# A change to a kernel

A Trainium2 kernel in raw Bass. Each change is traced through the code before it is run; then its result is given, and at the end why.

## The inputs

From the reference program:

~~~python
kernel_name = 'mk_cond_resid_d4_seqx_r8_183e9a'
~~~

The reference program's inputs, by name, type and shape:

~~~text
x: float32 [8, 128, 512]
itok_Bx16_0_63: int32 [8, 16]
itok_B_207_1644: int32 [8]
itok_B_0_4: int32 [8]
itok_B_0_7: int32 [8]
itok_B_2_6: int32 [8]
L0_cond_Wq: float32 [4096, 512]
L0_cond_Wk: float32 [1024, 512]
L0_cond_Wv: float32 [1024, 512]
L0_cond_Wo: float32 [512, 4096]
L0_cond_q_norm_w: float32 [128]
L0_cond_k_norm_w: float32 [128]
L0_cond_k_cache: float32 [64, 32, 8, 128]
L0_cond_v_cache: float32 [64, 32, 8, 128]
L1_cond_weight: float32 [512, 512]
L1_cond_lora_A: float32 [5, 512, 32]
L1_cond_lora_B_w: float32 [512, 32]
L2_cond_W: float32 [512, 512]
L2_cond_Wr: float32 [8, 512]
L2_cond_A: float32 [8, 16, 512]
L2_cond_B: float32 [8, 512, 16]
L3_cond_W_gate: float32 [1376, 512]
L3_cond_W_up: float32 [1376, 512]
L3_cond_W_down: float32 [512, 1376]
L3_cond_A_gate: float32 [1, 16, 16, 512]
L3_cond_B_gate: float32 [1, 16, 1376, 16]
L3_cond_A_up: float32 [1, 16, 16, 512]
L3_cond_B_up: float32 [1, 16, 1376, 16]
L3_cond_A_down: float32 [1, 16, 16, 1376]
L3_cond_B_down: float32 [1, 16, 512, 16]
~~~

## The kernel

This version passes the check below. Parts that the changes do not touch are left out, as marked.

~~~python
from contextlib import ExitStack
import numpy as np
import concourse.bass as bass
from concourse import mybir
F32 = mybir.dt.float32
F32R = mybir.dt.float32r
I32 = mybir.dt.int32
ALU = mybir.AluOpType
ACT = mybir.ActivationFunctionType
P = 128
B, S, HID = 8, 128, 512
D, HQ, HK = 128, 32, 8
REP = HQ // HK
# ... lines 14 to 17 left out
HALF = KEYS // 2
DC = HID // P
NT = HK * B
GW = (REP * DC + 2 * DC + REP * DC) * P
PIECES = 8
PW = GW // PIECES
WKV = REP * DC * P
WWO = WKV + 2 * DC * P
QKV_PIECES = -(-WWO // PW)
# ... lines 27 to 35 left out
BR = B * R3
# ... lines 37 to 39 left out
HB = B // 2
HT = HB * S
FW = (DC + 1) * P * 2 + HID + P
GU, DN = slice(0, 1280), slice(1280, 1920)
# ... lines 44 to 46 left out
def build(nc, t, out):
    ctx = ExitStack()
    with ctx:
        def sb(name, shape, dt=F32, where=ctx):
            return where.enter_context(nc.sbuf_tensor(name, shape, dt))
        def sem(name):
            return ctx.enter_context(nc.semaphore(name))
        ident = sb("ident", [P, P])
        spare = sb("spare", [P, 16])
        acc = sb("acc", [P, B, HID])
        banks = ctx.enter_context(nc.psum_tensor("banks", [P, 8, 512], F32))
        score_ps = [banks[:, 0:2, :], banks[:, 2:4, :]]
        pt_ps = banks[:, 4:6, :].rearrange("p a n -> p (a n)")[:, 0:KEYS]
        q_ps = banks[:, 6, :]
        misc_ps = banks[:, 7, :]
        kt_ps = banks[:, 0:2, :].rearrange("p a n -> p (a n)")[:, 0:KEYS]
# ... lines 63 to 102 left out
        w2_pair = sb("w2_pair", [P, 2, DC, HID], F32R)
        d_b = sb("d_b", [P, HID])
        b1_raw = sb("b1_raw", [P, HID])
        w1_pair = sb("w1_pair", [P, 2, DC, HID], F32R)
        a1_pair = sb("a1_pair", [P, 2, DC, P], F32R)
        gu_b = sb("gu_b", [P, 2, FP])
        d_a = sb("d_a", [P, FT, BR])
# ... lines 110 to 115 stand in the diff
        ra_pair = sb("ra_pair", [P, 2, DC, E + ER], F32R, where=mix)
        b2_raw = sb("b2_raw", [P, HID], where=mix)
        b2_pair = sb("b2_pair", [P, 2, HID], F32R, where=mix)
# ... lines 119 to 122 left out
        x2t_pair = sb("x2t_pair", [P, 2, DC, P], F32R, where=mix)
# ... lines 124 to 130 left out
        lbias = sb("lbias", [P, B, E], where=mix)
# ... lines 132 to 136 left out
        expl = sb("expl", [P, E], where=mix)
        gate = sb("gate", [P, E], where=mix)
        gsum = sb("gsum", [P, 1], where=mix)
# ... lines 140 to 150 stand in the diff
        act_pair = [sb(f"act_pair{i}", [P, 2, HT], F32R) for i in range(2)]
        ffn_bank = [banks[:, j, :] for j in range(HB)]
        t_ps, g_ps, u_ps, tg_ps = (banks[:, j, :] for j in range(4, 8))
        s_const = sem("s_const")
        s_trig = sem("s_trig")
        s_acc0 = sem("s_acc0")
# ... lines 157 to 160 left out
        w_hi, w_lo = sem("w_hi"), sem("w_lo")
# ... lines 162 to 199 left out
        w1_hi, w1_lo, w2_hi, w2_lo = sem("w1_hi"), sem("w1_lo"), sem("w2_hi"), sem("w2_lo")
# ... lines 201 to 203 left out
        lang_done, lbias_done = sem("lang_done"), sem("lbias_done")
# ... lines 205 to 209 left out
        gates = sem("gates")
# ... lines 211 to 215 left out
        x3_done, x3t_done, x3t_hi, x3t_lo = sem("x3_done"), sem("x3t_done"), sem("x3t_hi"), sem("x3t_lo")
        s_gu = [sem(f"s_gu{i}") for i in range(2)]
        s_dn = [sem(f"s_dn{i}") for i in range(2)]
        gu_hi, gu_lo = sem("gu_hi"), sem("gu_lo")
        dn_hi, dn_lo = sem("dn_hi"), sem("dn_lo")
        ga_got, ga_hi, ga_lo = sem("ga_got"), sem("ga_hi"), sem("ga_lo")
        db_hi, db_lo = sem("db_hi"), sem("db_lo")
        tg_done, tg_own, tg_hi, tg_lo = sem("tg_done"), sem("tg_own"), sem("tg_hi"), sem("tg_lo")
        g_done, u_done = sem("g_done"), sem("u_done")
# ... lines 225 to 227 left out
        td_own, td_hi, td_lo = sem("td_own"), sem("td_hi"), sem("td_lo")
        ffn_done, ffn_added = sem("ffn_done"), sem("ffn_added")
        block = ctx.enter_context(nc.Block())
        def product(e, dst, lhs, rhs, first, last):
            e.matmul(dst, lhs(0), rhs(0), start=first, stop=False)
            e.matmul(dst, lhs(0), rhs(1), start=False, stop=False)
            return e.matmul(dst, lhs(1), rhs(0), start=False, stop=last)
        def steps(e, step):
            step(0, 0)
            with e.Fori(0, (NT - PIECES - 2) // 2) as i:
                step(2 * i + 1, 1)
                step(2 * i + 2, 0)
            step(NT - PIECES - 1, 1)
            with e.Fori(0, (PIECES - 2) // 2) as i:
                step(2 * i + NT - PIECES, 0, w=False)
                step(2 * i + NT - PIECES + 1, 1, w=False)
            step(NT - 2, 0, x=False, w=False)
            step(NT - 1, 1, x=False, w=False, nxt=False)
        def tiles(e, half, step):
            odd = (half * FT) % 2
# ... lines 248 to 252 left out
        def settle(e, k):
            e.tensor_tensor(spare[:, k:k + 1], ident[:, 0:1], ident[:, 0:1], ALU.mult)
        @block.sync
        def _(sp):
            def load_x(n, par):
                sp.dma_start(x_raw[:, par, :], t["xT"][ds(n % B), :, :].rearrange("a p n -> p (a n)")).then_inc(s_xin[par], 16)
            def load_w(m, par):
                sp.dma_start(w_raw[:, par, :], t["w_att"][ds(m), :, :].rearrange("a p n -> p (a n)")).then_inc(s_win[par], 16)
            def load_kv(n, par, used=False):
                g, b = n // B, n % B
                _, pages = nc.values_load_multi_w_load_instructions(
                    t["pages"][ds(b), :], engines=[sp.engine], min_val=0, max_val=PAGES - 1,
                    skip_runtime_bounds_check_because="page numbers are below PAGES")
                if used:
                    sp.wait_ge(v_lo, n - 1)
                    sp.wait_ge(kt_done, n - 1)
                for j, page in enumerate(pages):
                    a = PSIZE * (j % 4)
                    sp.dma_start(kv_raw[a:a + PSIZE, par, j // 4, :],
                                 t["kv"][ds(g), ds(page), :, :].rearrange("g a s n -> s (g a n)")).then_inc(s_kvin[par], 16)
            load_x(0, 0)
            load_w(0, 0)
            load_w(1, 1)
# ... lines 276 to 278 left out
            _, lengths = nc.values_load_multi_w_load_instructions(
                t["seqlens"].unsqueeze(0), engines=[sp.engine], min_val=0, max_val=POS_END - 1,
                skip_runtime_bounds_check_because="cache lengths are below POS_END")
            for m in range(2, 4):
                sp.wait_ge(w_lo, m - 1)
                load_w(m, m % 2)
# ... lines 285 to 303 stand in the diff
                    load_w(n + 1 + PIECES, 1 - par)
                if x:
                    sp.wait_ge(x_lo, n + 2)
                    load_x(n + 3, 1 - par)
                load_kv(n + 2, par, True)
            last_w = NT - PIECES - 1
# ... lines 310 to 313 left out
            for n in range(last_w, NT - 2):
                step(n, n % 2, x=n + 3 < NT, w=False)
                if n == NT - PIECES + 1:
                    _, labels = nc.values_load_multi_w_load_instructions(
                        t["label"].unsqueeze(0), engines=[sp.engine], min_val=0, max_val=4,
                        skip_runtime_bounds_check_because="indices of block 1's LoRA are below 5")
                    sp.wait_ge(added, NT - PIECES)
# ... lines 321 to 325 left out
            _, loras = nc.values_load_multi_w_load_instructions(
                t["lora"].unsqueeze(0), engines=[sp.engine], min_val=0, max_val=15,
# ... lines 328 to 335 left out
            sp.dma_start(own_rows[:], t["own"]).then_inc(s_small, 16)
            for b in range(B):
                rows = slice(b * R3, (b + 1) * R3)
                for k in range(2):
                    sp.dma_start(gu_a[:, k, b, :], t["gu_a"][k, ds(loras[b]), :, :].rearrange("a p n -> p (a n)")).then_inc(s_ffs, 16)
                    sp.dma_start(gu_b[rows, k, :], t["gu_b"][k, ds(loras[b]), :, :].rearrange("a r n -> r (a n)")).then_inc(s_ffs, 16)
# ... lines 342 to 348 stand in the diff
                    sp.dma_start(raw[:, lo:hi], t["fw"][src, ds(ft), :, :].rearrange("a p n -> p (a n)")).then_inc(done, 16)
                if not (isinstance(m, int) and m < 2):
                    sp.wait_ge(gu_lo, m - 1)
                load(F_GATE, F_GATE_B, 0, s_gu[par])
                load(F_UP, F_UP_B, 1, s_gu[par])
                sp.dma_start(raw[:, F_GATE_B:F_GATE_B + P], gu_b[:, 0, ds(ft * P, P)]).then_inc(s_gu[par], 16)
                sp.dma_start(raw[:, F_UP_B:F_UP_B + P], gu_b[:, 1, ds(ft * P, P)]).then_inc(s_gu[par], 16)
                if not (isinstance(m, int) and m < 2):
# ... lines 357 to 363 stand in the diff
                tiles(sp, half, lambda ft, par: load_fw(half * FT + ft, ft, par))
            for b in range(B):
                sp.wait_ge(ffn_added, b + 1)
                sp.dma_start(out[b], acc[:, b, :]).then_inc(stored, 16)
            sp.wait_ge(stored, 16 * B)
        @block.gpsimd
        def _(pool):
# ... lines 371 to 374 left out
            def w_low(m, par):
                at = (m % (2 * PIECES)) * PW
                pool.wait_ge(w_hi, m + 1)
                pool.tensor_tensor(w_pair[:, 1, ds(at, PW)], w_raw[:, par, :],
                                   w_pair[:, 0, ds(at, PW)].bitcast(F32), ALU.subtract).then_inc(w_lo, 1)
# ... lines 380 to 397 left out
                h = D // 2
                pool.tensor_tensor(q_cos[:, :, 0:h], q_cos[:, :, 0:h], q_sin[:, :, h:D], ALU.add)
                pool.tensor_tensor(q_cos[:, :, h:D], q_cos[:, :, h:D], q_sin[:, :, 0:h], ALU.add).then_inc(q_rot, 1)
# ... lines 401 to 417 stand in the diff
                    q_norm(n + 1, 1 - par)
                if x:
                    x_low(n + 2, par)
                if w:
                    w_low(n + PIECES, par)
            steps(pool, step)
            pool.wait_ge(added, NT - PIECES)
# ... lines 425 to 432 left out
            def fw_low(m, par, cols, hi_sem, lo_sem):
                pool.wait_ge(hi_sem, m + 1)
                pool.tensor_tensor(fw_pair[par][:, 1, cols], fw_raw[par][:, cols], fw_pair[par][:, 0, cols].bitcast(F32),
                                   ALU.subtract).then_inc(lo_sem, 1)
            def ff_step(m, par):
                fw_low(m, par, GU, gu_hi, gu_lo)
                fw_low(m - 1, 1 - par, DN, dn_hi, dn_lo)
            fw_low(0, 0, GU, gu_hi, gu_lo)
            for half in range(2):
                if half:
                    ff_step(FT, FT % 2)
                tiles(pool, half, lambda ft, par: ff_step(half * FT + ft, par))
            fw_low(2 * FT - 1, 1, DN, dn_hi, dn_lo)
        @block.scalar
        def _(act):
            def copy_q(n):
                act.wait_ge(q_done, n + 1)
                if not (isinstance(n, int) and n == 0):
                    act.wait_ge(q_mul, 2 * n)
                act.activation(q_sb[:].rearrange("p h d -> p (h d)"), q_ps, ACT.Copy).then_inc(q_copied, 1)
            def square_q(n):
                act.wait_ge(q_copied, n + 1)
                for h in range(REP):
                    last = act.activation(q_ps[:, h * D:(h + 1) * D], q_sb[:, h, :], ACT.Square, accum_out=q_ss[:, h:h + 1])
                last.then_inc(q_sq, 1)
            def copy_kv(n, par):
                act.wait_ge(kvp_done, n + 1)
                if not (isinstance(n, int) and n < 2):
                    act.wait_ge(v_lo, n - 1)
                    act.wait_ge(kt_done, n - 1)
                act.activation(kv_raw[:, par, KC - 1, :], misc_ps[:, 0:2 * D], ACT.Copy).then_inc(kv_copied, 1)
                act.wait_ge(kv_copied, n + 1)
                act.activation(squares[:], kv_raw[:, par, KC - 1, 0:D], ACT.Square, accum_out=k_ss[:]).then_inc(k_sq, 1)
            def x_high(n, par):
                act.wait_ge(s_xin[par], 16 * (n // 2 + 1))
                if not (isinstance(n, int) and n < 2):
                    act.wait_ge(kvp_done, n - 1)
                act.activation(x_pair[par][:, 0], x_raw[:, par, :].rearrange("p (c n) -> p c n", c=DC),
                               ACT.Copy).then_inc(x_hi, 1)
            def v_high(n, par):
                act.wait_ge(s_kvin[par], 16 * NPP * (n // 2 + 1))
                if not (isinstance(n, int) and n < 2):
                    act.wait_ge(pv_done, n - 1)
                act.activation(v_pair[par][:, 0], kv_raw[:, par, :, D:2 * D], ACT.Copy).then_inc(v_hi, 1)
            def qt_high(n):
                act.wait_ge(qt_done, n + 1)
                act.activation(qt_pair[:, 0].rearrange("p h n -> p (h n)"), q_ps, ACT.Copy).then_inc(qt_hi, 1)
            def kt_high(n):
                act.wait_ge(kt_done, n + 1)
                act.activation(kt_pair[:, 0], kt_ps, ACT.Copy).then_inc(kt_hi, 1)
            def o_high(n):
                act.wait_ge(pv_done, n + 1)
                act.activation(o_pair[:, 0].rearrange("p h n -> p (h n)"), misc_ps, ACT.Copy).then_inc(o_hi, 1)
            def pt_high(n, h):
                act.wait_ge(t_done, REP * n + h + 1)
                act.activation(pt_pair[:, 0, h].rearrange("p c n -> p (c n)"), pt_ps, ACT.Copy).then_inc(pt_hi, 1)
# ... lines 489 to 493 left out
            def step(n, par, x=True, w=True, nxt=True):
                first = isinstance(n, int) and n == 0
# ... lines 496 to 498 left out
                if not first:
# ... lines 500 to 504 left out
                if nxt:
                    copy_q(n + 1)
                pt_high(n, 1)
                if nxt:
# ... lines 509 to 512 left out
                if nxt:
# ... lines 514 to 525 left out
            act.activation(w1_pair[:, 0].rearrange("p c n -> p (c n)"), w1_raw[:], ACT.Copy).then_inc(w1_hi, 1)
            o_high(NT - 1)
            def to_high(dst, src, done, count, hi_sem, scale=1.0):
                act.wait_ge(done, count)
                act.activation(dst, src, ACT.Copy, scale=scale).then_inc(hi_sem, 1)
            def x1t_high(b):
                to_high(x1t_pair[:, 0].rearrange("p c n -> p (c n)"), banks[:, 0, :], x1t_done, b + 1, x1t_hi)
            def x2t_high(b):
                to_high(x2t_pair[:, 0].rearrange("p c n -> p (c n)"), banks[:, 3, :], x2t_done, b + 1, x2t_hi)
            def low_high(b):
                to_high(low_pair[:, 0], banks[0:R1, 1, 0:P], low_done, b + 1, low_hi, LORA1_SCALE)
            def keep(x_sb, b, done, kept):
                to_high(acc[:, ds(b), :].rearrange("p b n -> p (b n)"), x_sb[:], done, b + 1, kept)
            def stage(b, nxt=True, after=True):
                act.wait_ge(gates, GSTEPS * b + 2)
                act.activation(expl[:], logits[:], ACT.Exp).then_inc(exp_done, 1)
                if nxt:
                    low_high(b + 1)
                    keep(x2_sb, b + 1, x2_done, x2_kept)
# ... lines 545 to 550 stand in the diff
                to_high(x3t_pair[:, 0, :, ds(b * S, S)], banks[:, 7, :].rearrange("p (c n) -> p c n", c=DC),
                        x3t_done, b + 1, x3t_hi)
            x1t_high(0)
            to_high(b1_pair[:, 0], b1_raw[0:R1], s_b1, 16, b1_hi)
            low_high(0)
            act.wait_ge(s_small, 16 * 6)
            act.activation(ra_pair[:, 0], ra_raw[:], ACT.Copy)
            act.activation(b2_pair[:, 0], b2_raw[:], ACT.Copy).then_inc(sm_hi, 1)
            to_high(w2_pair[:, 0].rearrange("p c n -> p (c n)"), w2_raw[:], s_w2, 16, w2_hi)
# ... lines 560 to 579 stand in the diff
                    act.wait_ge(down_done, m - 1)
                act.activation(fw_pair[par][:, 0, DN], fw_raw[par][:, DN], ACT.Copy).then_inc(dn_hi, 1)
            def swish(m, par):
# ... lines 583 to 596 stand in the diff
            lora_high(tg_pair[0], tg_own, 3, tg_hi)
            lora_high(td_pair, td_own, 1, td_hi)
            lora_high(tg_pair[1], tg_own, 4, tg_hi)
# ... lines 600 to 602 left out
            lora_high(td_pair, td_own, 2, td_hi)
        @block.vector
        def _(dve):
            def q_rope(n, k):
                if k == 0:
                    dve.wait_ge(q_copied, n + 1)
                    if not (isinstance(n, int) and n == 0):
                        dve.wait_ge(qt_done, n)
                dve.tensor_tensor((q_cos, q_sin)[k][:], q_sb[:], tabs[:, ds(n % B), k, :].broadcast_to([P, REP, D]),
                                  ALU.mult).then_inc(q_mul, 1)
            def k_rope(n, par):
                dve.wait_ge(k_rsd, n + 1)
                for k, dst in enumerate((k_cos, k_sin)):
                    dve.scalar_tensor_tensor(out=dst[:], in0=kv_raw[:, par, KC - 1, 0:D], scalar=k_rs[:, 0:1],
                                             in1=tabs[:, ds(n % B), 2 + k, :].rearrange("p a d -> p (a d)"),
                                             op0=ALU.mult, op1=ALU.mult).then_inc(k_mul, 1)
# ... lines 619 to 623 left out
            def low(hi_sem, count, pair, src, lo_sem):
                dve.wait_ge(hi_sem, count)
                dve.tensor_tensor(pair[1], src, pair[0].bitcast(F32), ALU.subtract).then_inc(lo_sem, 1)
            def qt_low(n):
                low(qt_hi, n + 1, [qt_pair[:, k].rearrange("p h n -> p (h n)") for k in range(2)], q_ps, qt_lo)
            def kt_low(n):
                low(kt_hi, n + 1, [kt_pair[:, k] for k in range(2)], kt_ps, kt_lo)
            def o_low(n):
                low(o_hi, n + 1, [o_pair[:, k].rearrange("p h n -> p (h n)") for k in range(2)], misc_ps, o_lo)
            def pt_low(n, h):
                low(pt_hi, REP * n + h + 1, [pt_pair[:, k, h].rearrange("p c n -> p (c n)") for k in range(2)],
                    pt_ps, pt_lo)
            def mask_max(n, par, h):
# ... lines 637 to 639 left out
                if not (isinstance(n, int) and n == 0):
# ... lines 641 to 649 left out
                dve.tensor_scalar(nbias[:, h:h + 1], smax[:, h:h + 1], q_rs[par][:, h:h + 1], -1.0,
                                  ALU.mult, ALU.mult).then_inc(biased, 1)
            def normalise(n, h):
# ... lines 653 to 655 left out
                dve.tensor_scalar(prob[:, h, :], prob[:, h, :], rsum[:, h:h + 1], None,
                                  ALU.mult).then_inc(normed, 1)
            def make_mask(n, par):
                if not (isinstance(n, int) and n < 2):
                    dve.wait_ge(masked, REP * (n - 1))
                dve.tensor_scalar(mask[:, par, 0:CACHE], iota[:], seq_f[:, ds(n % B)], NEG, ALU.is_ge,
                                  ALU.mult).then_inc(mask_done, 1)
            def w_high(m, par):
                dve.wait_ge(s_win[par], 16 * (m // 2 + 1))
                if not (isinstance(m, int) and m < PIECES):
                    dve.wait_ge(kvp_done, m - PIECES + 1)
                dve.tensor_scalar(w_pair[:, 0, ds((m % (2 * PIECES)) * PW, PW)], w_raw[:, par, :], 1.0, None,
                                  ALU.mult).then_inc(w_hi, 1)
            def add_attention(n):
# ... lines 670 to 676 stand in the diff
            cos, sin = trig[:, :, 0:h], trig[:, :, h:D]
            for k in range(2):
                scale = 1.0 if k == 0 else float(D) ** 0.5
                for j, (src, sign, tab) in enumerate(((cos, 1, 0), (cos, 1, 0), (sin, 1, 1), (sin, -1, 1))):
                    half = slice(h * (j % 2), h * (j % 2) + h)
                    last = dve.scalar_tensor_tensor(
# ... lines 683 to 689 stand in the diff
            dve.wait_ge(halves, 1)
            make_mask(0, 0)
            dve.wait_ge(tab_done, 1)
            q_rope(0, 0)
            q_rope(0, 1)
# ... lines 695 to 708 stand in the diff
                    o_low(n - 1)
                mask_max(n, par, 2)
                pt_low(n, 0)
                normalise(n, 2)
                if w:
                    w_high(n + PIECES, par)
                if nxt:
                    q_rope(n + 1, 0)
                pt_low(n, 1)
                if nxt:
                    q_rope(n + 1, 1)
                mask_max(n, par, 3)
                if nxt:
# ... lines 722 to 724 left out
                if nxt:
                    qt_low(n + 1)
                    kt_low(n + 1)
                if not first:
                    add_attention(n - 1)
                pt_low(n, 3)
                if first:
                    dve.wait_ge(s_acc0, 16)
# ... lines 733 to 735 left out
            low(w1_hi, 1, [flat(w1_pair[:, k]) for k in range(2)], w1_raw[:], w1_lo)
            o_low(NT - 1)
            add_attention(NT - 1)
            def begin_a(b):
                if isinstance(b, int) and b == 0:
# ... lines 741 to 745 left out
                dve.tensor_scalar(a1_pair[:, 0, :, 0:R1], a1_raw[:, ds(b), :, :].rearrange("p b c r -> p (b c) r"),
                                  1.0, None, ALU.mult).then_inc(a1_hi, 1)
                dve.tensor_scalar(x1_sb[:], acc[:, ds(b), :].rearrange("p b n -> p (b n)"), 1.0, None,
                                  ALU.mult).then_inc(x1_done, 1)
            def x1t_low(b):
                low(x1t_hi, b + 1, [flat(x1t_pair[:, k]) for k in range(2)], banks[:, 0, :], x1t_lo)
            def lora1_low(b):
                dve.wait_ge(low_hi, b + 1)
                dve.scalar_tensor_tensor(out=low_pair[:, 1], in0=banks[0:R1, 1, 0:P], scalar=LORA1_SCALE,
                                         in1=low_pair[:, 0].bitcast(F32), op0=ALU.mult,
                                         op1=ALU.subtract).then_inc(low_lo, 1)
            def end_a(b):
                dve.wait_ge(y1_done, b + 1)
                if not (isinstance(b, int) and b == 0):
                    dve.wait_ge(x2_kept, b)
                dve.tensor_tensor(x2_sb[:], banks[:, 2, :], x1_sb[:], ALU.add).then_inc(x2_done, 1)
            def gate_start(b):
                n = GSTEPS * b
                dve.wait_ge(hl_done, b + 1)
                dve.tensor_tensor(logits[:], banks[:, 4, 0:E], lbias[:, ds(b), :].rearrange("p b e -> p (b e)"),
# ... lines 766 to 770 left out
            def gate_end(b):
                n = GSTEPS * b
                every = logits[:].unsqueeze(1).broadcast_to([P, E, E])
                own = logits[:].unsqueeze(2).broadcast_to([P, E, E])
                dve.wait_ge(gates, n + 2)
                dve.tensor_tensor(above[:], every, own, ALU.is_gt)
                dve.tensor_tensor(equal[:], every, own, ALU.is_equal).then_inc(gates, 1)
                dve.wait_ge(gates, n + 3)
                dve.tensor_tensor(equal[:], equal[:], lower[:], ALU.mult).then_inc(gates, 1)
# ... lines 780 to 785 left out
                dve.scalar_tensor_tensor(out=gate[:], in0=rank[:], scalar=1.5, in1=expl[:], op0=ALU.is_lt,
                                         op1=ALU.mult).then_inc(gates, 1)
# ... lines 788 to 792 left out
                dve.tensor_scalar(gate[:], gate[:], grec[:], LORA2_SCALE, ALU.mult, ALU.mult).then_inc(gates, 1)
                dve.wait_ge(gates, n + 10)
                dve.tensor_tensor(hg[:], banks[:, 4, E:E + ER].rearrange("p (e r) -> p e r", e=E),
                                  gate[:].unsqueeze(2).broadcast_to([P, E, R2]), ALU.mult).then_inc(gates, 1)
            def end_b(b):
                dve.wait_ge(y2_done, b + 1)
                dve.wait_ge(x2_kept, b + 1)
                if not (isinstance(b, int) and b == 0):
                    dve.wait_ge(x3_kept, b)
                dve.tensor_tensor(x3_sb[:], banks[:, 6, :], acc[:, ds(b), :].rearrange("p b n -> p (b n)"),
                                  ALU.add).then_inc(x3_done, 1)
            def x2t_low(b):
                low(x2t_hi, b + 1, [flat(x2t_pair[:, k]) for k in range(2)], banks[:, 3, :], x2t_lo)
            def stage(b, nxt=True, after=True):
                gate_start(b)
                gate_end(b)
                if nxt:
# ... lines 810 to 815 stand in the diff
                    x2t_low(b + 1)
                end_b(b)
                if after:
# ... lines 819 to 824 stand in the diff
            lora1_low(0)
            dve.wait_ge(sm_hi, 1)
            dve.tensor_tensor(ra_pair[:, 1], ra_raw[:], ra_pair[:, 0].bitcast(F32), ALU.subtract)
# ... lines 828 to 833 left out
            dve.wait_ge(lang_done, 1)
            for b in range(B):
                last = dve.tensor_scalar(lbias[:, b, :], experts[:], lang_f[:, b:b + 1], LANG_BIAS,
# ... lines 837 to 859 stand in the diff
                dve.wait_ge(gsig_done, m + 1)
                dve.wait_ge(u_done, m + 1)
                if not (isinstance(m, int) and m == 0):
# ... lines 863 to 874 stand in the diff
                own(t_ps, half).then_inc(td_own, 1)
                low(td_hi, half + 1, [td_pair[:, j] for j in range(2)], own_f.rearrange("p b n -> p (b n)"), td_lo)
            def add_ffn(half):
# ... lines 878 to 890 stand in the diff
            down_lora(1, (tg_lo, 4))
            add_ffn(1)
        @block.tensor
        def _(pe):
            def group_at(n):
                return ((n // B) % 2) * GW
            def project_q(n, par, part):
                if part == 0:
                    pe.wait_ge(x_lo, n + 1)
                    pe.wait_ge(w_lo, (n // B) * PIECES + QKV_PIECES)
                    if not (isinstance(n, int) and n == 0):
                        pe.wait_ge(qt_lo, n)
                at = group_at(n)
                for c in range(2 * part, 2 * part + 2):
                    last = product(pe, q_ps, lambda k: x_pair[par][:, k, c, :],
                                   lambda k: w_pair[:, k, ds(at + c * REP * P, REP * P)], c == 0, c == DC - 1)
                if part == 1:
                    last.then_inc(q_done, 1)
            def project_kv(n, par):
                if isinstance(n, int) and n == 1:
                    pe.wait_ge(kv_copied, 1)
                elif not (isinstance(n, int) and n == 0):
                    pe.wait_ge(o_lo, n - 1)
                at = group_at(n) + WKV
                for c in range(DC):
                    last = product(pe, misc_ps[:, 0:2 * D], lambda k: x_pair[par][:, k, c, :],
                                   lambda k: w_pair[:, k, ds(at + c * 2 * D, 2 * D)], c == 0, c == DC - 1)
                last.then_inc(kvp_done, 1)
            def transpose_q(n):
                pe.wait_ge(q_rot, n + 1)
                pe.wait_ge(q_sq, n + 1)
                for h in range(REP):
                    last = pe.transpose(q_ps[:, h * P:(h + 1) * P], q_cos[:, h, :], ident[:])
                last.then_inc(qt_done, 1)
            def transpose_cached_k(n, par):
                pe.wait_ge(s_kvin[par], 16 * NPP * (n // 2 + 1))
                if not (isinstance(n, int) and n == 0):
# ... lines 928 to 933 left out
            def scores(n, h):
# ... lines 935 to 937 left out
                elif h > 1:
                    pe.wait_ge(masked, REP * n + h - 1)
                elif not (isinstance(n, int) and n == 0):
                    pe.wait_ge(masked, REP * n)
                for a in range(2):
                    last = product(pe, score_ps[h % 2][:, a, 0:HALF], lambda k: qt_pair[:, k, h, :],
                                   lambda k: kt_pair[:, k, a * HALF:(a + 1) * HALF], True, True)
                last.then_inc(scored, 1)
            def transpose_p(n, h):
                pe.wait_ge(normed, REP * n + h + 1)
                if not (isinstance(n, int) and n == 0 and h == 0):
                    pe.wait_ge(pt_lo, REP * n + h)
                for c in range(KC):
                    last = pe.transpose(pt_ps[:, c * P:(c + 1) * P], prob[:, h, c * P:(c + 1) * P], ident[:])
                last.then_inc(t_done, 1)
            def values(n, par):
                pe.wait_ge(pt_lo, REP * (n + 1))
                pe.wait_ge(v_lo, n + 1)
                for c in range(KC):
                    last = product(pe, misc_ps.rearrange("p (h n) -> p h n", h=REP),
                                   lambda k: v_pair[par][:, k, c, :], lambda k: pt_pair[:, k, :, c, :],
                                   c == 0, c == KC - 1)
                last.then_inc(pv_done, 1)
            def project_out(n, part, steady=True):
                if part == 0:
# ... lines 963 to 965 left out
                    pe.wait_ge(w_lo, (n // B) * PIECES + PIECES)
                at = group_at(n) + WWO
                for h in range(2 * part, 2 * part + 2):
                    last = product(pe, misc_ps, lambda k: o_pair[:, k, h, :],
                                   lambda k: w_pair[:, k, ds(at + h * HID, HID)], h == 0, h == REP - 1)
                if part == 1:
                    last.then_inc(wo_done, 1)
            def step(n, par, x=True, w=True, nxt=True):
                first = isinstance(n, int) and n == 0
                scores(n, 0)
                scores(n, 1)
                if not first:
# ... lines 978 to 980 left out
                if nxt:
# ... lines 982 to 984 left out
                if nxt:
# ... lines 986 to 988 left out
                if not first:
                    project_out(n - 1, 0, nxt)
                if nxt:
# ... lines 992 to 994 left out
                if not first:
# ... lines 996 to 1008 left out
            def transpose4(bank, src):
                for c in range(DC):
                    last = pe.transpose(bank[:, c * P:(c + 1) * P], src[:, c * P:(c + 1) * P], ident[:])
                return last
            def linear(dst, xt, w, stop):
                for c in range(DC):
                    last = product(pe, dst, lambda k: xt[:, k, c, :], lambda k: w[:, k, c, :], c == 0,
                                   stop and c == DC - 1)
                return last
            def x1_transpose(b):
                pe.wait_ge(x1_done, b + 1)
                transpose4(banks[:, 0, :], x1_sb).then_inc(x1t_done, 1)
            def lora1(b):
                pe.wait_ge(x1t_lo, b + 1)
                pe.wait_ge(a1_lo, b + 1)
                for c in range(DC):
                    last = product(pe, banks[:, 1, 0:P], lambda k: a1_pair[:, k, c, :], lambda k: x1t_pair[:, k, c, :],
                                   c == 0, c == DC - 1)
                last.then_inc(low_done, 1)
            def block1(b):
                linear(banks[:, 2, :], x1t_pair, w1_pair, False)
                pe.wait_ge(low_lo, b + 1)
                product(pe, banks[:, 2, :], lambda k: low_pair[:, k, :], lambda k: b1_pair[:, k, :],
                        False, True).then_inc(y1_done, 1)
# ... lines 1033 to 1049 stand in the diff
                if after:
                    x1_transpose(b + 2)
                pe.wait_ge(x3_done, b + 1)
                transpose4(banks[:, 7, :], x3_sb).then_inc(x3t_done, 1)
            x1_transpose(0)
            lora1(0)
            pe.wait_ge(w1_lo, 1)
            pe.wait_ge(b1_lo, 1)
            block1(0)
# ... lines 1059 to 1081 stand in the diff
                                                             (1, u_ps, F_UP, F_UP_B, act_done, u_done)):
                    if not (isinstance(m, int) and m == 0):
                        pe.wait_ge(sem_read, m)
                    for c in range(DC):
                        product(pe, dst, lambda j: fw_pair[par][:, j, at + c * P:at + (c + 1) * P],
                                lambda j: x3t_pair[:, j, c, tokens(half)], c == 0, False)
                    if isinstance(m, int) and m == half * FT:
                        pe.wait_ge(tg_lo, 2 * half + k + 1)
                    product(pe, dst, lambda j: fw_pair[par][:, j, at_b:at_b + P], lambda j: tg_pair[k][:, j, :],
                            False, True).then_inc(sem_done, 1)
# ... lines 1092 to 1097 stand in the diff
                for j in range(HB):
                    product(pe, ffn_bank[j], lambda k: act_pair[par][:, k, j * S:(j + 1) * S],
                            lambda k: fw_pair[par][:, k, F_DOWN:F_DOWN_A], start, False)
                product(pe, t_ps, lambda k: fw_pair[par][:, k, F_DOWN_A:FW], lambda k: act_pair[par][:, k, :],
                        start, stop).then_inc(down_done, 1)
            def down_lora(half):
                pe.wait_ge(td_lo, half + 1)
                for j in range(HB):
                    product(pe, ffn_bank[j], lambda k: td_pair[:, k, j * S:(j + 1) * S], lambda k: db_pair[:, k, :],
                            False, True).then_inc(ffn_done, 1)
            def ff_tiles(half):
                def ff_step(ft, par):
# ... lines 1110 to 1117 stand in the diff
            down(FT - 1, (FT - 1) % 2, stop=True)
            gate_up_lora(1, 1)
            gate_up(1, FT, FT % 2)
            pe.wait_ge(db_lo, 1)
# ... lines 1122 to 1125 left out
def rope_rows():
    inv = (1.0 / 10000.0 ** (np.arange(0, D, 2, dtype=np.float64) / D)).astype(np.float32)
    pos = np.arange(POS_END - 1 + S, dtype=np.float32)
    angle = (pos[:, None] * inv[None, :]).astype(np.float64)
    return np.concatenate([np.cos(angle), np.sin(angle)], 1).astype(np.float32)
def kernel(**inputs):
# ... lines 1132 to 1142 left out
    w_att = np.concatenate([wq, wkv, wo], 2).reshape(HK, P, PIECES, PW).transpose(0, 2, 1, 3).reshape(NT, P, PW)
    kv = np.stack([i["L0_cond_k_cache"], i["L0_cond_v_cache"]], 3)
    kv = kv.transpose(2, 0, 1, 3, 4).reshape(HK, PAGES, PSIZE, 2 * D)
    arrays = {
        "x": x,
        "xT": x.reshape(B, S, DC, P).transpose(0, 3, 2, 1).reshape(B, P, DC * S),
# ... lines 1149 to 1166 left out
    arrays.update({
# ... lines 1168 to 1175 left out
        "own": np.kron(np.eye(B), np.full((R3, 1), LORA3_SCALE)).astype(np.float32),
# ... lines 1177 to 1191 left out
~~~

## The check

Each version is built for the chip and then run in the instruction-level simulator with its race detector on. The run must end, and the outputs must be finite and agree with the reference within bounds. A version can fail by a data race, a semaphore race, a deadlock, NaN or inf, wrong values, a read of memory that it has not written, or a refusal by the build. The simulator fills memory that was never written with NaN and refuses most reads of bytes that still belong to an earlier tile.

## Change 1, to the kernel above

~~~diff
--- before.py
+++ after.py
@@ -110,6 +110,10 @@
         gu_a = sb("gu_a", [P, 2, B, DC * R3])
         x3t_pair = sb("x3t_pair", [P, 2, DC, B * S], F32R)
         own_rows = sb("own_rows", [P, B])
+        ga_f = sb("ga_f", [P, 2, DC, BR])
+        ga_pair = [sb(f"ga_pair{i}", [P, 2, DC, BR], F32R) for i in range(2)]
+        tg_pair = [sb(f"tg_pair{i}", [P, 2, HT], F32R) for i in range(2)]
+        fw_pair0 = sb("fw_pair0", [P, 2, FW], F32R)
         mix = ExitStack()
         b1_pair = sb("b1_pair", [R1, 2, HID], F32R, where=mix)
         ra_raw = sb("ra_raw", [P, DC, E + ER], where=mix)
@@ -140,11 +144,8 @@
         grec = sb("grec", [P, 1], where=mix)
         mix.close()
         fw_raw = [w2_raw[:, 0:FW], sb("fw_raw1", [P, FW])]
-        fw_pair = [sb(f"fw_pair{i}", [P, 2, FW], F32R) for i in range(2)]
-        ga_f = sb("ga_f", [P, 2, DC, BR])
-        ga_pair = [sb(f"ga_pair{i}", [P, 2, DC, BR], F32R) for i in range(2)]
+        fw_pair = [fw_pair0, sb("fw_pair1", [P, 2, FW], F32R)]
         db_pair = sb("db_pair", [P, 2, HID], F32R)
-        tg_pair = [sb(f"tg_pair{i}", [P, 2, HT], F32R) for i in range(2)]
         td_pair = sb("td_pair", [P, 2, HT], F32R)
         own_f, sig, gsig, act_f = (w1_raw[:, j * HT:(j + 1) * HT] for j in range(4))
         own_f = own_f.rearrange("p (b n) -> p b n", b=HB)
@@ -285,19 +286,19 @@
             for b in range(B):
                 sp.dma_start(trig[:, b, :], t["trig"][ds(lengths[b], S), :]).then_inc(s_trig, 16)
             sp.dma_start(wnorm, t["wnorm"].partition_broadcast(P)).then_inc(s_trig, 16)
-            sp.wait_ge(w_lo, 3)
-            load_w(4, 0)
-            load_kv(0, 0)
-            load_x(1, 1)
-            load_kv(1, 1)
-            for m in range(5, PIECES):
+            for m in range(4, PIECES):
                 sp.wait_ge(w_lo, m - 1)
                 load_w(m, m % 2)
-            sp.dma_start(acc[:], t["x"].rearrange("b s n -> s b n")).then_inc(s_acc0, 16)
+                if m == 5:
+                    load_kv(0, 0)
+                    load_x(1, 1)
+                if m == 6:
+                    load_kv(1, 1)
             sp.wait_ge(x_lo, 1)
             load_x(2, 0)
             sp.wait_ge(w_lo, PIECES - 1)
             load_w(PIECES, 0)
+            sp.dma_start(acc[:], t["x"].rearrange("b s n -> s b n")).then_inc(s_acc0, 16)
             def step(n, par, x=True, w=True):
                 if w:
                     sp.wait_ge(w_lo, n + PIECES)
@@ -342,7 +343,6 @@
                 sp.dma_start(d_a[:, :, rows], t["d_a"][ds(loras[b]), :, :, :].rearrange("a p f r -> p (a f) r")).then_inc(s_ffs, 16)
                 sp.dma_start(d_b[rows, :], t["d_b"][ds(loras[b]), :, :].rearrange("a r n -> r (a n)")).then_inc(s_ffs, 16)
             sp.wait_ge(s_ffs, 16 * 6 * B)
-            sp.wait_ge(x3_done, B)
             def load_fw(m, ft, par):
                 raw = fw_raw[par]
                 def load(lo, hi, src, done):
@@ -357,7 +357,9 @@
                     sp.wait_ge(dn_lo, m - 1)
                 load(F_DOWN, F_DOWN_A, 2, s_dn[par])
                 sp.dma_start(raw[:, F_DOWN_A:FW], d_a[:, ds(ft), :].rearrange("p f n -> p (f n)")).then_inc(s_dn[par], 16)
+            sp.wait_ge(w2_lo, 1)
             load_fw(0, 0, 0)
+            sp.wait_ge(x3t_lo, B)
             for half in range(2):
                 if half:
                     load_fw(FT, 0, FT % 2)
@@ -401,17 +403,18 @@
             pool.memset(mask[:, :, CACHE:KEYS], 0.0)
             pool.memset(half_neg[:], -0.5).then_inc(halves, 1)
             x_low(0, 0)
-            for m in range(QKV_PIECES):
+            for m in range(QKV_PIECES + 1):
                 w_low(m, m % 2)
             pool.wait_ge(halves, 1)
             k_norm(0)
             q_rotate(0)
             q_norm(0, 0)
             x_low(1, 1)
-            for m in range(QKV_PIECES, PIECES):
-                w_low(m, m % 2)
+            w_low(PIECES - 2, 0)
             def step(n, par, x=True, w=True, nxt=True):
                 v_low(n, par)
+                if isinstance(n, int) and n == 0:
+                    w_low(PIECES - 1, 1)
                 if nxt:
                     k_norm(n + 1)
                     q_rotate(n + 1)
@@ -545,6 +548,8 @@
                 to_high(hgt_pair[:, 0], banks[:, 5, 0:P], hgt_done, b + 1, hgt_hi)
                 if nxt:
                     x2t_high(b + 1)
+                else:
+                    lora_high(tg_pair[0], tg_own, 1, tg_hi)
                 if after:
                     x1t_high(b + 2)
                 keep(x3_sb, b, x3_done, x3_kept)
@@ -560,20 +565,23 @@
             keep(x2_sb, 0, x2_done, x2_kept)
             x2t_high(0)
             x1t_high(1)
+            def lora_high(pair, done, n, hi_sem):
+                to_high(pair[:, 0], own_f.rearrange("p b n -> p (b n)"), done, n, hi_sem)
+            def gu_high(m, par):
+                act.wait_ge(s_gu[par], 16 * 4 * (m // 2 + 1))
+                if not (isinstance(m, int) and m < 2):
+                    act.wait_ge(u_done, m - 1)
+                act.activation(fw_pair[par][:, 0, GU], fw_raw[par][:, GU], ACT.Copy).then_inc(gu_hi, 1)
             with act.Fori(0, B - 2) as b:
                 stage(b)
+            for k in range(2):
+                to_high(ga_pair[k][:, 0], ga_f[:, k], ga_got, k + 1, ga_hi)
+            gu_high(0, 0)
             stage(B - 2, after=False)
             stage(B - 1, nxt=False, after=False)
             act.wait_ge(x3t_lo, B)
             act.wait_ge(s_ffs, 16 * 6 * B)
             act.activation(db_pair[:, 0], d_b[:], ACT.Copy).then_inc(db_hi, 1)
-            for k in range(2):
-                to_high(ga_pair[k][:, 0], ga_f[:, k], ga_got, k + 1, ga_hi)
-            def gu_high(m, par):
-                act.wait_ge(s_gu[par], 16 * 4 * (m // 2 + 1))
-                if not (isinstance(m, int) and m < 2):
-                    act.wait_ge(u_done, m - 1)
-                act.activation(fw_pair[par][:, 0, GU], fw_raw[par][:, GU], ACT.Copy).then_inc(gu_hi, 1)
             def dn_high(m, par):
                 act.wait_ge(s_dn[par], 16 * 2 * (m // 2 + 1))
                 if not (isinstance(m, int) and m < 2):
@@ -583,14 +591,10 @@
                 act.wait_ge(g_done, m + 1)
                 act.activation(sig, g_ps, ACT.Sigmoid).then_inc(sig_done, 1)
                 to_high(act_pair[par][:, 0], act_f, act_done, m + 1, act_hi)
-            def lora_high(pair, done, n, hi_sem):
-                to_high(pair[:, 0], own_f.rearrange("p b n -> p (b n)"), done, n, hi_sem)
             def ff_step(m, par):
                 gu_high(m, par)
                 dn_high(m - 1, 1 - par)
                 swish(m - 1, 1 - par)
-            gu_high(0, 0)
-            lora_high(tg_pair[0], tg_own, 1, tg_hi)
             lora_high(tg_pair[1], tg_own, 2, tg_hi)
             tiles(act, 0, ff_step)
             ff_step(FT, FT % 2)
@@ -670,7 +674,7 @@
                 dve.wait_ge(wo_done, n + 1)
                 dst = acc[:, ds(n % B), :].rearrange("p a n -> p (a n)")
                 dve.tensor_tensor(dst, misc_ps, dst, ALU.add).then_inc(added, 1)
-            for m in range(4):
+            for m in range(QKV_PIECES):
                 w_high(m, m % 2)
             dve.wait_ge(s_trig, 16 * (B + 1))
             h = D // 2
@@ -683,7 +687,7 @@
                         out=tabs[:, :, 2 * k + tab, half], in0=src, scalar=sign * scale,
                         in1=wnorm[:, k, half].unsqueeze(1).broadcast_to([P, B, h]), op0=ALU.mult, op1=ALU.mult)
             last.then_inc(tab_done, 1)
-            w_high(4, 0)
+            w_high(QKV_PIECES, QKV_PIECES % 2)
             dve.wait_ge(s_const, 48)
             dve.tensor_copy(seq_f[:], seq_i[:]).then_inc(seq_done, 1)
             dve.wait_ge(seq_done, 1)
@@ -695,14 +699,15 @@
             k_rope(0, 0)
             qt_low(0)
             kt_low(0)
-            for m in range(5, PIECES):
-                w_high(m, m % 2)
+            w_high(PIECES - 2, 0)
             def step(n, par, x=True, w=True, nxt=True):
                 first = isinstance(n, int) and n == 0
                 mask_max(n, par, 0)
                 mask_max(n, par, 1)
                 normalise(n, 0)
                 normalise(n, 1)
+                if first:
+                    w_high(PIECES - 1, 1)
                 if nxt:
                     make_mask(n + 1, 1 - par)
                 if not first:
@@ -810,6 +815,8 @@
                     lora1_low(b + 1)
                     end_a(b + 1)
                 low(hgt_hi, b + 1, [hgt_pair[:, k] for k in range(2)], banks[:, 5, 0:P], hgt_lo)
+                if not nxt:
+                    gate_up_lora(0, banks[:, 0, :])
                 if after:
                     begin_a(b + 2)
                 if nxt:
@@ -819,6 +826,16 @@
                     x1t_low(b + 2)
                 low(x3t_hi, b + 1, [x3t_pair[:, k, :, ds(b * S, S)] for k in range(2)],
                     banks[:, 7, :].rearrange("p (c n) -> p c n", c=DC), x3t_lo)
+            def own(src, half):
+                return dve.tensor_tensor(own_f, src.rearrange("p (b n) -> p b n", b=HB),
+                                         own_rows[:, half * HB:(half + 1) * HB].unsqueeze(2).broadcast_to([P, HB, S]),
+                                         ALU.mult)
+            def gate_up_lora(n, bank=tg_ps, used=None):
+                dve.wait_ge(tg_done, n + 1)
+                if used:
+                    dve.wait_ge(*used)
+                own(bank, n // 2).then_inc(tg_own, 1)
+                low(tg_hi, n + 1, [tg_pair[n % 2][:, j] for j in range(2)], own_f.rearrange("p b n -> p (b n)"), tg_lo)
             begin_a(0)
             x1t_low(0)
             low(b1_hi, 1, [b1_pair[:, k] for k in range(2)], b1_raw[0:R1], b1_lo)
@@ -837,23 +854,19 @@
                                          ALU.is_equal, ALU.mult)
             last.then_inc(lbias_done, 1)
             low(w2_hi, 1, [flat(w2_pair[:, k]) for k in range(2)], w2_raw[:], w2_lo)
+            dve.wait_ge(lbias_done, 1)
             with dve.Fori(0, B - 2) as b:
                 stage(b)
-            stage(B - 2, after=False)
-            stage(B - 1, nxt=False, after=False)
             dve.wait_ge(s_ffs, 16 * 6 * B)
             for k in range(2):
                 for c in range(DC):
                     last = dve.tensor_copy(ga_f[:, k, c].rearrange("p (b r) -> p b r", b=B),
                                            gu_a[:, k, :, c * R3:(c + 1) * R3])
                 last.then_inc(ga_got, 1)
-            low(db_hi, 1, [db_pair[:, k] for k in range(2)], d_b[:], db_lo)
             for k in range(2):
                 low(ga_hi, k + 1, [ga_pair[k][:, j] for j in range(2)], ga_f[:, k], ga_lo)
-            def own(src, half):
-                return dve.tensor_tensor(own_f, src.rearrange("p (b n) -> p b n", b=HB),
-                                         own_rows[:, half * HB:(half + 1) * HB].unsqueeze(2).broadcast_to([P, HB, S]),
-                                         ALU.mult)
+            stage(B - 2, after=False)
+            stage(B - 1, nxt=False, after=False)
             def gated(m, par):
                 dve.wait_ge(sig_done, m + 1)
                 dve.tensor_tensor(gsig, g_ps, sig, ALU.mult).then_inc(gsig_done, 1)
@@ -863,12 +876,6 @@
                     dve.wait_ge(act_lo, m)
                 dve.tensor_tensor(act_f, u_ps, gsig, ALU.mult).then_inc(act_done, 1)
                 low(act_hi, m + 1, [act_pair[par][:, k] for k in range(2)], act_f, act_lo)
-            def gate_up_lora(n, used=None):
-                dve.wait_ge(tg_done, n + 1)
-                if used:
-                    dve.wait_ge(*used)
-                own(tg_ps, n // 2).then_inc(tg_own, 1)
-                low(tg_hi, n + 1, [tg_pair[n % 2][:, j] for j in range(2)], own_f.rearrange("p b n -> p (b n)"), tg_lo)
             def down_lora(half, used):
                 dve.wait_ge(down_done, (half + 1) * FT)
                 dve.wait_ge(*used)
@@ -878,13 +885,13 @@
                 for b in range(half * HB, (half + 1) * HB):
                     dve.wait_ge(ffn_done, b + 1)
                     dve.tensor_tensor(acc[:, b, :], ffn_bank[b % HB], acc[:, b, :], ALU.add).then_inc(ffn_added, 1)
-            gate_up_lora(0)
-            gate_up_lora(1, (tg_lo, 1))
+            gate_up_lora(1, banks[:, 1, :], (tg_lo, 1))
+            low(db_hi, 1, [db_pair[:, k] for k in range(2)], d_b[:], db_lo)
             gated(0, 0)
             tiles(dve, 0, gated)
-            gate_up_lora(2, (tg_lo, 2))
+            gate_up_lora(2, used=(tg_lo, 2))
             down_lora(0, (tg_lo, 3))
-            gate_up_lora(3, (td_lo, 1))
+            gate_up_lora(3, used=(td_lo, 1))
             gated(FT, FT % 2)
             add_ffn(0)
             tiles(dve, 1, lambda ft, par: gated(FT + ft, par))
@@ -1033,17 +1040,37 @@
             def x2_transpose(b):
                 pe.wait_ge(x2_done, b + 1)
                 transpose4(banks[:, 3, :], x2_sb).then_inc(x2t_done, 1)
+            def tokens(half):
+                return slice(half * HT, (half + 1) * HT)
+            def gate_up_lora(half, k, bank=tg_ps):
+                if half == 0:
+                    pe.wait_ge(ga_lo, k + 1)
+                    pe.wait_ge(x3t_lo, HB)
+                elif k == 0:
+                    pe.wait_ge(x3t_lo, B)
+                else:
+                    pe.wait_ge(tg_own, 2 * half + k)
+                for c in range(DC):
+                    last = product(pe, bank, lambda j: ga_pair[k][:, j, c, :], lambda j: x3t_pair[:, j, c, tokens(half)],
+                                   c == 0, c == DC - 1)
+                last.then_inc(tg_done, 1)
             def stage(b, nxt=True, after=True):
                 pe.wait_ge(x2t_lo, b + 1)
                 linear(banks[:, 4, 0:E + ER], x2t_pair, ra_pair, True).then_inc(hl_done, 1)
                 if nxt:
                     lora1(b + 1)
                     block1(b + 1)
+                else:
+                    linear(banks[:, 6, :], x2t_pair, w2_pair, False)
+                    gate_up_lora(0, 0, banks[:, 0, :])
                 pe.wait_ge(gates, GSTEPS * b + GSTEPS)
                 pe.transpose(banks[:, 5, 0:P], hg[:].rearrange("p e r -> p (e r)"), ident[:]).then_inc(hgt_done, 1)
-                linear(banks[:, 6, :], x2t_pair, w2_pair, False)
-                if nxt:
+                if nxt:
+                    pe.wait_ge(w2_lo, 1)
+                    linear(banks[:, 6, :], x2t_pair, w2_pair, False)
                     x2_transpose(b + 1)
+                else:
+                    gate_up_lora(0, 1, banks[:, 1, :])
                 pe.wait_ge(hgt_lo, b + 1)
                 product(pe, banks[:, 6, :], lambda k: hgt_pair[:, k, :], lambda k: b2_pair[:, k, :],
                         False, True).then_inc(y2_done, 1)
@@ -1059,23 +1086,10 @@
             x2_transpose(0)
             x1_transpose(1)
             pe.wait_ge(sm_lo, 1)
-            pe.wait_ge(w2_lo, 1)
             with pe.Fori(0, B - 2) as b:
                 stage(b)
             stage(B - 2, after=False)
             stage(B - 1, nxt=False, after=False)
-            pe.wait_ge(x3t_lo, B)
-            def tokens(half):
-                return slice(half * HT, (half + 1) * HT)
-            def gate_up_lora(half, k):
-                if half == 0:
-                    pe.wait_ge(ga_lo, k + 1)
-                if half or k:
-                    pe.wait_ge(tg_own, 2 * half + k)
-                for c in range(DC):
-                    last = product(pe, tg_ps, lambda j: ga_pair[k][:, j, c, :], lambda j: x3t_pair[:, j, c, tokens(half)],
-                                   c == 0, c == DC - 1)
-                last.then_inc(tg_done, 1)
             def gate_up(half, m, par):
                 pe.wait_ge(gu_lo, m + 1)
                 for k, dst, at, at_b, sem_read, sem_done in ((0, g_ps, F_GATE, F_GATE_B, gsig_done, g_done),
@@ -1092,6 +1106,8 @@
             def down(m, par, start=False, stop=False):
                 pe.wait_ge(dn_lo, m + 1)
                 pe.wait_ge(act_lo, m + 1)
+                if isinstance(m, int) and m == 0:
+                    pe.wait_ge(tg_own, 2)
                 if isinstance(m, int) and m == FT:
                     pe.wait_ge(ffn_added, HB)
                     pe.wait_ge(td_own, 1)
@@ -1110,8 +1126,6 @@
                     gate_up(half, half * FT + ft, par)
                     down(half * FT + ft - 1, 1 - par, start=isinstance(ft, int) and ft == 1)
                 tiles(pe, half, ff_step)
-            gate_up_lora(0, 0)
-            gate_up_lora(0, 1)
             gate_up(0, 0, 0)
             ff_tiles(0)
             gate_up_lora(1, 0)
~~~

### Trace

1. The hunks in order.
 - Allocation: `ga_f`, `ga_pair`, `tg_pair` and `fw_pair0` move ahead of `mix`, so they do not reuse its bytes. `fw_pair[1]`, `fw_raw[1]`, `db_pair`, `td_pair` and `act_pair` still follow `mix.close()`.
 - SP prologue: one loop loads w pieces 4..7; the kv, x and `acc` loads shift.
 - SP feed-forward: `x3_done` wait removed; `w2_lo` before `load_fw(0, 0, 0)`, `x3t_lo >= B` after it.
 - Pool: `w_low` 0..5 first, 6 before the steps, 7 inside step 0.
 - Act: `ga_pair` and `gu_high(0, 0)` move ahead of the last two stages; `lora_high(tg_pair[0], ...)` goes into the last stage.
 - DVE: `w_high` 0..4, 5, 6, 7 regrouped; `ga_f`, `ga_lo` and the first `gate_up_lora` earlier; new wait on `lbias_done`; `db_pair` low later.
 - PE: two half-0 adapter products move into the last stage, to banks 0 and 1; the `x3t_lo` and `w2_lo` waits move; `down` gains `tg_own >= 2`.

2. Prologue counts. GW = (16+8+16)*128 = 5120, PW = 640, WWO = 3072, so QKV_PIECES = 5. DVE issues 0..4, `w_high(5, 1)`, `w_high(6, 0)`, `w_high(7, 1)`. Pool issues 0..5, 6, 7. Each piece appears once on each engine, with parity m % 2. `w_lo` reaches m+1 after piece m, the same numbering as before.

3. Does the new SP loop hang? m=4 needs w_lo 3, m=5 needs 4, and DVE produces 0..4 with no other wait. `w_high(5)` follows the tables, which need `s_trig`; those DMAs are issued before m=4. m=6 needs w_lo 5; m=7 needs 6, which is piece 5. By then kv(0), x(1) and kv(1) are issued. Piece 6 on DVE stands behind `kt_low(0)`, which needs kv(0): issued after m=5. On Pool, piece 6 follows `x_low(1, 1)`, which needs x(1): also issued. So w_lo 7 arrives and `load_w(8)` and `acc` go out.

4. Step 0. Pool's `w_low(PIECES - 1, 1)` needs w_hi 8, given by DVE after `normalise(0, 1)`. That needs scores, fed by q and k of tile 0, and `q_norm(0, 0)`, which Pool issued before. PE takes piece 7 only in `project_out(0, ...)`, issued in step 1, with its wait of 8. SP's step 0 waits w_lo 8, then loads 9 into slot 1, which piece 7 has left. `w_high(8)` needs s_win[0] at 80: loads 0, 2, 4, 6, 8. `s_acc0` comes after w_lo 7, which does not depend on `acc`. No cycle appears in the printed lines; Act's step prefix is left out.

5. Could two loads share a semaphore ambiguously? `load_w(8)` follows w_lo 7, so load 6 has been consumed; `load_x(2, 0)` follows x_lo 1. One load per parity is outstanding, which respects the Trainium skill's rule about two DMAs in flight on one semaphore.

6. `load_fw(0, 0, 0)` writes `w2_raw[:, 0:FW]`. Its readers are Act's copy (w2_hi) and DVE's `low(w2_hi, 1, ..., w2_lo)`, which waits for that copy. w2_lo = 1 covers both. The gu_b and d_a sources are behind `s_ffs` 16*6*B. FW = 1920 fits in w2's 2048 columns.

7. Slot 1 overlays `mix`. SP now waits `x3t_lo >= B` before it. That follows Act's `keep(x3_sb, B-1)`, in queue order before `x3t_high(B-1)`, and PE's final transposes. Act itself waits x3t_lo B before `db_pair` and later overlays. Everything written earlier (`ga_f`, `ga_pair`, `fw_pair0`, `tg_pair[0]`) lies outside `mix`. DVE's `ga_f` copies still stand behind the full `s_ffs`.

8. Early ga work, deadlock? DVE finishes its loop at stage B-3, copies `ga_f`, then waits ga_hi 1 and 2. Act gives these right after its own loop, whose last waits concern stage B-3 products, so DVE has already supplied them. `gu_high(0, 0)` needs s_gu[0] = 64, from four loads gated only by w2_lo and s_ffs. Act is not caught.

9. PSUM in the last stage. Bank 0 last held x1t of B-1; PE waited `x1t_lo` B inside `lora1(B-1)` at stage B-2, after both readers. Bank 1 held low of B-1; `block1(B-1)` waited `low_lo` B. The linear into bank 6 is now ahead of the gates wait: bank 6's earlier reader is `end_b(B-2)`, and PE waited `x3_done` B-1 at the end of stage B-2. Its accumulation stays open across writes to banks 0, 5 and 1, but the skill's zero region is only the bank written, so bank 6's bits survive. Its last product adds with start False.

10. `gate_up_lora(0, k)` reads tokens 0:512, tiles 0..3, and waits x3t_lo HB = 4; the tiles still being written have other columns. ga_lo k+1 covers the stationary pair.

11. `own_f` aliases `w1_raw`, whose readers ended at w1_lo. DVE writes it at tg_own 1, Act copies it, and `low` waits tg_hi 1. The next own waits `(tg_lo, 1)`, so neither reader is still active. Order in stage B-1: Act does hgt_hi, then tg_hi; DVE does hgt_lo, then tg_own; PE needs hgt_lo only after issuing both adapter products. No ring. `own_rows` arrives on s_small; the count of 6 on Act includes lines left out, but DVE's dependence through sm_hi is as before.

12. Removed PE wait `x3t_lo >= B` before `gate_up(0, 0, 0)`. Bank 5 was released by hgt_lo B, bank 6 by x3_done B, tokens by step 10, and the weights by gu_lo 1. Then tg_lo 1 and 2 gate the adapter products.

13. `down(0)` starts banks 0..3 and 4. Banks 0 and 1 are read by the two owns: `pe.wait_ge(tg_own, 2)`, and m = 0 is an int since `start` uses the same int ft = 1. Bank 2 is released by x2_done, bank 3 by x2t_lo, bank 4 by gates. Half 1: `gate_up_lora(1, 0)` uses bank 7 and now waits x3t_lo B, exactly its last readers; the second waits tg_own 3. tg_pair[0] is rewritten after tg_own 3, hence after tg_done 3, hence after PE's half-0 readers in program order.

14. Names and space. `own` and `gate_up_lora` on DVE, `lora_high` and `gu_high` on Act, `tokens` on PE are defined before the first stage call; the changed `used=` calls match the new signature. With BR of 128 (inferred), 35840 bytes move ahead of `mix`. The peak grows only if `mix` exceeds the 39424 bytes still following it; the printed part of `mix` is smaller, but its rest and the attention tensors beneath are left out, so neither the total nor that overlay can be formed.

15. No fault follows from the printed lines. The riskiest new access is writing bank 0 and 1 adapters just before the down products; `pe.wait_ge(tg_own, 2)` closes it. The unseen overlay of shifted `mix` tensors on attention memory is the residual doubt, as a race. The forecast is a pass.

Verdict before the run: it passes the check (chance of passing: 75 in 100).

### Result

The version passed the check.

## Why change 1 passed

A near version failed with a data race:

~~~text
RaceCondition: Single-core race (core 0)
READ(lbias) without proper synchronization with prior op WRITE(lbias) which is DVE instruction #2584, but this READ is only synchronized with DVE instructions through #2583.
Prior Instruction I-4488 : DVE TensorScalarPtr wait:S[lang_done]>=1 out=[dt.float32@lbias_set:[[64, 128], [1, 8]]] in=[dt.float32@experts_set:[[8, 128], [1, 8]], dt.float32@lang_f_set:[[8, 128], [1, 1]], 5] op0=AluOpType.is_equal reverse0=False op1=AluOpType.mult reverse1=False apply_transpose=False is_tensor_scalar_addr=False is_scalar_tensor_tensor=False is_tensor_tensor_scan=False negate_second_output=False 
[cut]
~~~

From that version to this one:

~~~diff
--- before.py
+++ after.py
@@ -855,4 +855,5 @@
             last.then_inc(lbias_done, 1)
             low(w2_hi, 1, [flat(w2_pair[:, k]) for k in range(2)], w2_raw[:], w2_lo)
+            dve.wait_ge(lbias_done, 1)
             with dve.Fori(0, B - 2) as b:
                 stage(b)
~~~

The place that could most easily have broken is the read of `lbias` in DVE's `gate_start`: `dve.tensor_tensor(logits[:], banks[:, 4, 0:E], lbias[:, ds(b), :]...`. DVE itself writes `lbias` shortly before, in the loop ending in `last.then_inc(lbias_done, 1)`. Program order on one engine does not complete that write: the Trainium skill says the drain between Vector instructions does not make a same-engine read-after-write safe, and that a semaphore does.

The line that keeps it right is `dve.wait_ge(lbias_done, 1)`, placed before `with dve.Fori(0, B - 2) as b:`, which covers every stage's read.

The near version lacks just that line. Its message names READ(lbias) against a DVE write with `op0=AluOpType.is_equal`, synchronized only through #2583 while the write is #2584. The partition stride 64 with `[1, 8]` fits one slice `lbias[:, b, :]`; likely it is the first one, since the message gives it `wait:S[lang_done]>=1`, the wait that stands right before the loop.

In the kernel before the change no such wait is printed on DVE in this stretch; the printed order runs through PE. PE's wait on `w2_lo` stood before its whole loop there; `w2_lo` rises on DVE after the `lbias` writes, and `hl_done`, for which `gate_start` waits, came behind that wait, so it ordered those writes before the read. The change moves that wait behind `hl_done`.

On a chip. No chip run of this version is shown, and a pass in the simulator leaves that open.

The trace in hindsight. The forecast was right, but its reasons missed the main risk. Step 1 lists "new wait on `lbias_done`", and no later step takes it up or follows the moved PE `w2_lo` wait to DVE's `lbias` read. Step 12 treats only the removed `x3t_lo` wait; the removed `w2_lo` wait is not tested there.

Recounted: GW 5120, PW 640, WWO 3072, QKV_PIECES 5, s_win[0] at 80 and s_gu[0] at 64 all hold, and 35840 bytes holds if BR is 128. 

Steps 9, 11 and 13 close the bank and `own_f` reuse soundly. The run settles the space and overlay doubt of step 14 for the checker. Steps 4 and 14 lean on left-out lines, and step 11 in part.

To carry over. When a cross-engine wait moves later, list the same-engine write-then-read pairs it ordered by a round trip through another engine; on VectorE each such pair that no other wait still covers needs a wait or an explicit drain, as `lbias` does here.
